# A change to a kernel

A Trainium2 kernel in raw Bass. Each change is traced through the code before it is run; then its result is given, and at the end why.

## The inputs

From the reference program:

~~~python
kernel_name = 'mk_gnn_preln_d4_gnn_r32_6e41b1'
~~~

The reference program's inputs, by name, type and shape:

~~~text
x: float32 [3125, 64]
src: int32 [103125]
dst: int32 [103125]
edge_attr_64: float32 [103125, 64]
edge_weight: float32 [103125]
edge_weight_n2: float32 [103125]
L0_gnn_W: float32 [64, 64]
L0_gnn_b: float32 [64]
L0_gnn_eps: float32 []
L1_gnn_W: float32 [64, 64]
L1_gnn_b: float32 [64]
L2_gnn_W: float32 [64, 64]
L2_gnn_b: float32 [64]
L2_gnn_deg_coeff: float32 [2]
L2_gnn_coeff_param: float32 [3]
L2_gnn_scale_param: float32 [1]
L3_gnn_W1: float32 [64, 128]
L3_gnn_b1: float32 [128]
L3_gnn_W2: float32 [128, 64]
L3_gnn_b2: float32 [64]
L3_gnn_bn_gamma: float32 [64]
L3_gnn_bn_beta: float32 [64]
~~~

## The kernel

This version passes the check below. Parts that the changes do not touch are left out, as marked.

~~~python
import numpy as np
import concourse.bass as bass
from concourse import mybir
from contextlib import ExitStack
N = 3125
E = 103125
D = 64
P = 128
HID = 128
NB = -(-N // P)
NP_ = NB * P
GROUP = 8 * P
SPAN = 64
NG = -(-E // GROUP)
NT = -(-E // P)
TPP = 7
WIN = 8
A = 8
BW = -(-N // A)
NPAIR = -(-N // (WIN * 4 * 2))
NWIN = NPAIR * 8
ROWS = A * BW
ROW_BUFS = 4
# ... lines 24 to 26 left out
NTP = NT + BATCH + (NT + BATCH) % 2
CHANNELS = 3
# ... lines 29 to 32 left out
RING = 5
COUNT_BUFS = 10
MOST = 2048
def gnn(nc, x_in, src_g, dst_g, src_t, dst_t, dst_n, ew_t, ew2_t, edge_attr,
        w0T, b0, eps0, w1T, b1, w2, b2, deg_coeff, coeff_param, scale_param,
        w3a, b3a, w3b, b3b, bn_gamma, bn_beta, out):
    f32, bf16, f16, i32 = mybir.dt.float32, mybir.dt.bfloat16, mybir.dt.float16, mybir.dt.int32
    ALU, ACT, AX = mybir.AluOpType, mybir.ActivationFunctionType, mybir.AxisListType
    ds = bass.ds
    ctx = ExitStack()
    with ctx:
# ... lines 44 to 51 left out
        count = nc.dram_tensor("count", [NP_, NP_], f16)
# ... lines 53 to 68 left out
        ident = sb("ident", [P, P])
# ... lines 70 to 83 left out
        xc = sb("xc", [P, NB, D])
# ... lines 85 to 88 left out
        deg_rows = sb("deg_rows", [NB, P])
        inv_row = sb("inv_row", [NB, P])
        idx = sb("idx", [P, ROW_BUFS, 8], i32)
        pass_room = sb("pass_room", [P, ROW_BUFS * 8 * D + 2 * 8 * 2 * D + 2 * 8 * SPAN])
        in_window = sb("in_window", [P, 4, BATCH, WIN], f16)
        lhs_words, rhs_words = (4 * BATCH * n // 2 for n in (CHANNELS * A * WIN, BW + 1))
        visit_room = sb("visit_room", [P, lhs_words + rhs_words])
        stage = sb("stage", [P, 4, BW])
        deg_parts = sb("deg_parts", [D, NWIN])
        deg_sel = sb("deg_sel", [D, WIN])
        deg_out = sb("deg_out", [NWIN // 4, 4, WIN])
# ... lines 100 to 104 left out
        many = sb("many", [NB, P])
        many_blocks = sb("many_blocks", [NB, 1])
        gather_i = sb("gather_i", [1, 1], i32)
# ... lines 108 to 113 left out
        coef = sb("coef", [P, 24])
        zero_h = sb("zero_h", [P, P], f16)
        zeros = sb("zeros", [P, BW + 1])
        arena = sb("arena", [P, max(NP_ + 4 * RING * BW, NTP * CHANNELS * A // 2, 8 * NP_ // 2)])
        rows_words, msg_words = ROW_BUFS * 8 * D, 2 * 8 * 2 * D
        rows_in = pass_room[:, 0:rows_words].rearrange("p (s n) -> p s n", s=ROW_BUFS)
        msg_ea = pass_room[:, rows_words:rows_words + msg_words].rearrange("p (s t n) -> p s t n", s=2, t=8)
        onehot = pass_room[:, rows_words + msg_words:rows_words + msg_words + 8 * SPAN]
        window_lhs = visit_room[:, 0:lhs_words].bitcast(f16).rearrange("p (k t n) -> p k t n", k=4, t=BATCH)
        window_rhs = visit_room[:, lhs_words:].bitcast(f16).rearrange("p (k t n) -> p k t n", k=4, t=BATCH)
        def prep(n, dt=f32):
            v = arena[:, n * TPP * P:(n + 1) * TPP * P]
            return v if dt == f32 else v.bitcast(dt)
        edge_values = arena[:, 0:NTP * CHANNELS * A // 2].bitcast(f16).rearrange("p (c a t) -> p c a t", c=CHANNELS, a=A)
        acc_flat = acc[:, :]
        x_flat, h_flat, xc_flat = (t[:, :, :].rearrange("p b d -> p (b d)") for t in (x, h, xc))
        inv_bc = arena[:, 0:NP_]
        rings = arena[:, NP_:NP_ + 4 * RING * BW].rearrange("p (r s w) -> p r s w", r=4, s=RING)
        base_in, pos_t, clamp_t, neg_t = (rings[:, r] for r in range(4))
        tile_words = NP_ // 2
        count_tiles = [room[:, n * tile_words:(n + 1) * tile_words].bitcast(f16)
                       for room, n in [(visit_room, n) for n in range(2)] + [(pass_room, n) for n in range(3)]
                       + [(arena, n) for n in range(5)]]
        sums = arena[:, 5 * tile_words:5 * tile_words + NP_]
        h_parts = arena[:, 5 * tile_words + NP_:6 * tile_words + NP_].bitcast(f16).rearrange("p (b c) -> p b c", b=NB)
        unit = arena[:, 0:NP_].rearrange("p (b c) -> p b c", b=NB)
        hT = hT_all[0:D, :]
        unit_hi = hT_all[:, 0:NP_ // 2].bitcast(f16)
        unit_lo = hT_all[:, NP_ // 2:NP_].bitcast(f16)
        unit_hi_lo = arena[:, 2 * RING * BW + NP_:2 * RING * BW + NP_ + NP_ // 2].bitcast(f16)
        stage_count = stage[:, :, :].bitcast(f16)[0:D, :, 0:BW]
        hidden = rows_in[:, 0:2, :]
        win_ps = pb("win_ps", [P, 2, 512])
        agg_ps = pb("agg_ps", [P, 2, 512])
        misc = pb("misc", [P, 4, 512])
# ... lines 149 to 154 stand in the diff
                 "iota_made bounds_ok ranges_ok ident_ok rhs_ones zero_ok prep_sp_z prep_sp "
                 "tables_ok var_ready std_ready h_ready table_st tr_ready tr_taken z_ready mm_ready "
                 "idx_ready idx_copied msg_ready oh_ready agg_done pass_done "
                 "in_window_ok visit_ready visit_done win_done staged deg_parts_ok "
                 "deg_mm deg_copied deg_st deg_ld rdeg_ok "
                 "wh_ready norm2_ready norm_ready inv_ready inv_tr inv_copied inv_st inv_ld "
                 "cos_ready pn_ready sub_done clamp_ready tb_ready gain_ready prop_done prop_taken "
                 "prop_tr hid_ready hid_act out_ready out_act bn_var bn_std bn_done bn_tr "
                 "pool_ranges most_ready most_mm one_ready one_mm h_scaled "
                 "x_ready out_st dve_seq act_seq gp_seq count_pad many_ok many_mm gather_ok acc_cleared "
# ... lines 165 to 173 left out
        count_ld = [sem(f"count_ld{i}") for i in range(COUNT_BUFS)]
        base_ld = [sem(f"base_ld{i}") for i in range(RING)]
        block = ctx.enter_context(nc.Block())
        HALF = [NG - NG // 2, NG // 2]
# ... lines 178 to 182 left out
        def masked(eng, value, mask):
            low = nc.s_assert_within(value & mask, 0, mask, skip_runtime_bounds_check_because="it is masked")
            return eng.snap(low)
        def load_ranges(eng, regs, it, groups):
            eng.reg_load(regs[0:10 * groups], ranges[0:1, ds(it * 10, 10 * groups)])
# ... lines 188 to 190 left out
        def window_ranges(engine, k, link):
            lo_bc, hi_bc = prep(6)[0:NG, 0:NT], prep(7)[0:NG, 0:NT]
            lo_cand, end_cand = window_slots(k)
            row = window_row[:, 2 * k:2 * k + 2]
            link(engine.tensor_scalar(row[:, 0:1], row_of[:, :], 4.0 * WIN, float(k * WIN), ALU.mult, ALU.add))
# ... lines 196 to 216 left out
        def load_choice(eng):
            eng.wait_ge(s["gather_ok"], 1)
            return eng.value_load(gather_i[0:1, 0:1], min_val=0, max_val=NB * P * P)
        @block.sync
        def _(sp):
# ... lines 222 to 228 left out
            for n, a in enumerate((deg_coeff, coeff_param, scale_param, eps0)):
                at = (0, 2, 5, 6)[n]
                sp.dma_start(coef[:, at:at + a.shape[1]], a.partition_broadcast(P)).then_inc(s["coef_in"], 16)
# ... lines 232 to 235 left out
            for d, n, g in ((tile_lo_d, 6, group_lo), (tile_hi_d, 7, group_hi)):
                sp.dma_start(prep(n), d[:].rearrange("(o t) -> o t", o=1).partition_broadcast(P)).then_inc(s["bounds_ld"], 16)
                sp.dma_start(g[:, :], d[0:NG * 8].rearrange("(g t) -> g t", t=8)).then_inc(s["bounds_ld"], 16)
# ... lines 239 to 248 left out
            def load_ea(it, half, use):
                sp.wait_ge(group_done[half], use + 1)
                sp.dma_start(msg_ea[:, half, :, D:2 * D], edges_of(it).rearrange("(p t) d -> p t d", p=P)).then_inc(ea_in[half], 16)
# ... lines 252 to 261 left out
            for k in range(4):
                sp.dma_start(base_T[NWIN * WIN + k * rows:NWIN * WIN + (k + 1) * rows, :].rearrange("r (a b) -> (r a) b", a=A),
                             zeros[0:rows * A, 0:BW]).then_inc(stage_st[k], 16)
                sp.dma_start(count[NWIN * WIN + k * rows:NWIN * WIN + (k + 1) * rows, 0:ROWS].rearrange("r (a b) -> r a b", a=A),
                             zeros[0:rows * A, :].bitcast(f16)[:, 0:BW]).then_inc(stage_st[k], 16)
            sp.dma_start(count[:, ROWS:NP_].rearrange("(b p) n -> p b n", p=P),
                         bc(zeros[:, :].bitcast(f16)[:, 0:NP_ - ROWS], 1, NB)).then_inc(s["count_pad"], 16)
            sp.dma_start(deg_d[NWIN * WIN:NP_].rearrange("(o n) -> o n", o=1), zeros[0:1, 0:NP_ - NWIN * WIN]).then_inc(s["deg_st"], 16)
# ... lines 270 to 276 left out
            def store_windows(it, first, end):
                for k in range(first, end):
                    sp.wait_ge(s["staged"], it * 4 + k + 3)
                    sp.dma_start(base_T[ds(it * 32 + k * WIN, WIN), :].rearrange("d (a b) -> a d b", a=A),
                                 stage[D:P, k, :]).then_inc(stage_st[k], 16)
                    sp.dma_start(count[ds(it * 32 + k * WIN, WIN), 0:ROWS].rearrange("d (a b) -> a d b", a=A),
                                 stage_count[:, k, :]).then_inc(stage_st[k], 16)
            def feed_group(it, m, quad):
                store_windows(it, 0, 1)
                if not isinstance(it, int) or it + AHEAD + ROW_BUFS < NG:
# ... lines 287 to 291 left out
            last_quad = (NG - AHEAD - ROW_BUFS) // ROW_BUFS
            with sp.Fori(0, last_quad) as i:
# ... lines 294 to 297 left out
            for it in range(2 * NPAIR + 2, NG):
                load_ea(it, it % 2, it // 2)
            sp.wait_ge(s["deg_copied"], 1)
            sp.dma_start(deg_d[0:NWIN * WIN].rearrange("(j w d) -> w j d", j=4, d=WIN), deg_out[:, :, :]).then_inc(s["deg_st"], 16)
            sp.wait_ge(s["deg_st"], 32)
            sp.dma_start(deg_rows[:, :], deg_d[:].rearrange("(b p) -> b p", p=P)).then_inc(s["deg_ld"], 16)
            gather = load_choice(sp)
            def load_count(layer, q, k):
                first = layer == 1 and isinstance(q, int) and q < COUNT_BUFS
                sp.wait_ge(s["count_used"], NB + COUNT_BUFS if first else layer * NB + q + 1)
                sp.dma_start_transpose(count_tiles[k], count[:, ds(q * P, P)]).then_inc(count_ld[k], 16)
            for k in range(4):
                sp.wait_ge(stage_st[k], 32 * (2 * NPAIR + 1))
            sp.wait_ge(s["count_pad"], 16)
            with sp.If(gather > 0):
                store_table(1)
            with sp.Else():
                count_loop(sp, lambda q, k, use: load_count(0, q, k))
                sp.sem_inc(s["table_st"], 16)
                for q in range(COUNT_BUFS // 2):
                    load_count(1, q, q)
            clamped = load_clamped(sp)
            with sp.If(clamped > 0):
                sp.wait_ge(s["inv_copied"], 1)
                sp.dma_start(inv_norm_d[:].rearrange("(b p) -> b p", p=P), inv_row[:, :]).then_inc(s["inv_st"], 16)
                sp.wait_ge(s["inv_st"], 16)
                sp.dma_start(inv_bc, inv_norm_d[:].rearrange("(o n) -> o n", o=1).partition_broadcast(P)).then_inc(s["inv_ld"], 16)
            with sp.Fori(0, A) as a:
                for k in range(NB):
                    sp.wait_ge(s["gain_ready"], a * NB + k + 1)
                    sp.dma_start(base_in[:, k % RING, :], base_T[k * P:(k + 1) * P, ds(a * BW, BW)]).then_inc(base_ld[k % RING], 16)
            sp.wait_ge(s["prop_done"], A * NB + RING)
            with sp.If(gather > 0):
                store_table(3)
            with sp.Else():
                for q in range(COUNT_BUFS // 2, COUNT_BUFS):
                    load_count(1, q, q)
                with sp.Fori(1, NB // COUNT_BUFS) as i:
                    for k in range(COUNT_BUFS):
                        load_count(1, i * COUNT_BUFS + k, k)
                for q in range(NB // COUNT_BUFS * COUNT_BUFS, NB):
                    load_count(1, q, q % COUNT_BUFS)
                sp.sem_inc(s["table_st"], 16)
# ... lines 341 to 345 left out
        def _(gp):
            acc_i = acc_flat.bitcast(i32)
            nc.gpsimd.iota(row_of_i[:, :], [[0, 1]], base=0, channel_multiplier=1).then_inc(s["iota_made"], 1)
            nc.gpsimd.iota(acc_i[:, 0:NP_], [[1, NP_]], base=0, channel_multiplier=0).then_inc(s["iota_made"], 1)
            gp.sem_inc(s["tb_ready"], RING)
            steps = [0]
            def link(ins):
                steps[0] += 1
                ins.then_inc(s["gp_seq"], 1)
                gp.wait_ge(s["gp_seq"], steps[0])
# ... lines 356 to 359 left out
            gp.sem_inc(s["pool_ranges"], 1)
# ... lines 361 to 363 left out
            def gather_rows(p, it, buf, ready, signal, **add):
                gp.wait_ge(ready, max(p - 1, 0) * NG + it + 1 if isinstance(it, int) else gp.snap(groups, min_val=0) + 1)
# ... lines 366 to 373 left out
            def gather_pass(p):
                def one(it, half, use):
                    gp.wait_ge(group_done[half], HALF[half] * p + 1 + use)
                    nc.gpsimd.tensor_copy(idx[:, half, :], src_group[:, ds(it * 8, 8)]).then_inc(s["idx_copied"], 1)
# ... lines 378 to 393 left out
            clamped = load_clamped(gp)
            with gp.If(clamped > 0):
                with gp.Fori(0, A) as a:
                    for k in range(NB):
                        gp.wait_ge(base_ld[k % RING], (a * (NB // RING) + k // RING + 1) * 16)
                        gp.wait_ge(s["clamp_ready"], a * NB + k + 1)
                        nc.gpsimd.tensor_tensor(base_in[:, k % RING, :], base_in[:, k % RING, :],
                                                clamp_t[:, k % RING, :], ALU.mult).then_inc(s["tb_ready"], 1)
# ... lines 402 to 404 left out
        def _(act):
            done = [0]
            def link(ins):
                done[0] += 1
                ins.then_inc(s["act_seq"], 1)
                act.wait_ge(s["act_seq"], done[0])
            act.sem_inc(s["staged"], 2)
# ... lines 412 to 415 left out
            for m in range(ROW_BUFS):
                nc.scalar.copy(idx[:, m, :], src_group[:, m * 8:(m + 1) * 8]).then_inc(s["idx_ready"], 1)
            std(0)
            act.wait_ge(s["prep_sp_z"], 1)
            for v in (prep(5)[:, 0:NT], coef[:, 7:8]):
                link(nc.scalar.activation(v, v, ACT.Abs))
                link(nc.scalar.activation(v, v, ACT.Exp, scale=-1.0))
                link(nc.scalar.activation(v, v, ACT.Ln, bias=1.0))
            nc.scalar.activation(coef[:, 2:5], coef[:, 2:5], ACT.Exp).then_inc(s["prep_sp"], 1)
            def take_transposed(n):
                for q in range(TR_GROUPS):
                    w = min(4, NB - 4 * q) * P
                    act.wait_ge(s["tr_ready"], n * TR_GROUPS + q + 1)
                    nc.scalar.copy(hT[:, q * 512:q * 512 + w], misc[0:D, q % 3, 0:w]).then_inc(s["tr_taken"], 1)
            take_transposed(0)
            def relu_group(m, quad, last=False):
                act.wait_ge(row_in[m], quad * P + P)
                act.wait_ge(group_done[m % 2], quad * 2 + m // 2 + 1)
                nc.scalar.activation(msg_ea[:, m % 2, :, 0:D], rows_in[:, m, :].rearrange("p (t d) -> p t d", d=D),
                                     ACT.Relu).then_inc(s["msg_ready"], 1)
                if not last:
                    nc.scalar.copy(idx[:, m, :], src_group[:, ds(quad * (8 * ROW_BUFS) + 8 * (ROW_BUFS + m), 8)]).then_inc(s["idx_ready"], 1)
            def take_windows(it, first, end):
                for k in range(first, end):
                    act.wait_ge(s["win_done"], it * 4 + k + 1)
                    nc.scalar.copy(deg_parts[:, ds(it * 4 + k, 1)], win_ps[0:D, k % 2, BW:BW + 1])
                    act.wait_ge(stage_st[k], it * 32 + 32)
                    nc.scalar.copy(stage_count[:, k, :], win_ps[0:D, k % 2, 0:BW])
                    nc.scalar.copy(stage[D:P, k, :], win_ps[D:P, k % 2, 0:BW]).then_inc(s["staged"], 1)
            def finish_group(it, m, quad):
                take_windows(it, 0, 1)
                later = isinstance(it, int) and it + AHEAD + ROW_BUFS >= NG
                relu_group((m + AHEAD) % ROW_BUFS, quad + (m + AHEAD) // ROW_BUFS, later)
                take_windows(it, 1, 4)
            for it in range(AHEAD):
                relu_group(it, 0)
            last_quad = (NG - AHEAD - ROW_BUFS) // ROW_BUFS
            with act.Fori(0, last_quad) as i:
                for m in range(ROW_BUFS):
# ... lines 455 to 464 stand in the diff
                    if layer == 0:
                        take_transposed(1)
                with act.Else():
                    if layer == 0:
                        act.sem_inc(s["tr_taken"], TR_GROUPS)
                    for j in range(0, 7, 2):
                        act.wait_ge(s["sum_done"], layer * 7 + j + 1)
                        w = sum_ps[j].shape[-1]
                        nc.scalar.copy(sums[:, j * 512:j * 512 + w], sum_ps[j]).then_inc(s["sums_ready"], 1)
# ... lines 474 to 479 left out
            clamped = load_clamped(act)
            with act.If(clamped > 0):
                take_transposed(3)
                act.wait_ge(s["inv_tr"], 1)
                nc.scalar.copy(inv_row[:, :], misc[0:NB, 3, 0:P]).then_inc(s["inv_copied"], 1)
                with act.Fori(0, A) as a:
                    for k in range(NB):
                        n = a * NB + k
                        act.wait_ge(s["cos_ready"], n + 1)
                        act.wait_ge(s["prop_done"], n + 1)
                        nc.scalar.activation(pos_t[:, k % RING, :], cos_ps[k % RING], ACT.Relu, scale=coef[:, 12:13])
                        nc.scalar.activation(neg_t[:, k % RING, :], cos_ps[k % RING], ACT.Relu, scale=coef[:, 13:14]).then_inc(s["pn_ready"], 1)
                    act.wait_ge(s["prop_done"], a * NB + NB + RING)
                    nc.scalar.copy(acc_flat[0:D, ds(a * BW, BW)], prop_ps).then_inc(s["prop_taken"], 1)
            with act.Else():
                for q in range(TR_GROUPS):
                    at, w = q * 512, min(4, NB - 4 * q) * P
# ... lines 497 to 509 stand in the diff
                w = min(4, NB - 4 * q) * P
                act.wait_ge(s["hid_ready"], q + 1)
                if q >= 2:
                    act.wait_ge(s["out_ready"], q - 1)
                nc.scalar.activation(hidden[:, q % 2, 0:w], misc[:, q % 2, 0:w], ACT.Relu, bias=b3a_c[:, :]).then_inc(s["hid_act"], 1)
                act.wait_ge(s["out_ready"], q + 1)
                nc.scalar.activation(hT[:, q * 512:q * 512 + w], misc[0:D, 2 + q % 2, 0:w], ACT.Identity, bias=col64[:, 0:1]).then_inc(s["out_act"], 1)
# ... lines 517 to 519 left out
        def _(dve):
            done = [0]
            def link(ins):
                done[0] += 1
                ins.then_inc(s["dve_seq"], 1)
                dve.wait_ge(s["dve_seq"], done[0])
# ... lines 526 to 530 left out
            v.memset(window_rhs[:, :, :, BW:BW + 1], 1.0)
            v.memset(dst_tile[:, NT:NTP], float(NOWHERE))
# ... lines 533 to 535 left out
            link(v.tensor_copy(iota_node[:, :], acc_flat.bitcast(i32)[:, 0:NP_]))
            v.tensor_copy(iota_bw[:, :], iota_node[:, 0:BW])
            v.memset(agg_ps[:, :, :], 0.0)
            link(v.tensor_scalar(ident[:, :], iota_node[:, 0:P], row_of[:, :], None, ALU.is_equal))
            v.tensor_copy(ident_h[:, :], ident[:, :])
            v.memset(acc_flat, 0.0)
            v.tensor_reduce(deg_sel[:, :], ident[0:D, 0:D].rearrange("p (a d) -> p d a", d=WIN), AX.X, ALU.add).then_inc(s["ident_ok"], 1)
            dve.wait_ge(s["dst_nat_in"], 16)
            nat = prep(0, i32).rearrange("p (t e) -> p t e", t=TPP)
            v.tensor_reduce(tile_lo[:, :], nat, AX.X, ALU.min)
            v.tensor_reduce(tile_hi[:, :], nat, AX.X, ALU.max).then_inc(s["bounds_ok"], 1)
            def layernorm_relu(n):
                link(v.tensor_reduce(stat[:, 0, :], x[:, :, :], AX.X, ALU.add))
# ... lines 549 to 555 left out
                v.scalar_tensor_tensor(h[:, :, :], xc[:, :, :], 0.0, bc(stat[:, 3, :], 2, D), ALU.max, ALU.mult).then_inc(s["h_ready"], 1)
# ... lines 557 to 575 left out
            v.tensor_copy(coef[:, 7:8], coef[:, 5:6]).then_inc(s["prep_sp_z"], 1)
# ... lines 577 to 585 left out
            v.tensor_reduce(base_most[:, 0:1], cut, AX.X, ALU.max).then_inc(s["most_ready"], 1)
# ... lines 587 to 626 left out
            dve.sem_inc(s["ranges_ok"], 1)
# ... lines 628 to 638 left out
            for a in range(A):
                last = v.tensor_scalar(edge_values[:, 0, a, 0:NT], chunk_h[:, :], float(a), None, ALU.is_equal)
            link(last)
            for c in range(2):
                link(v.tensor_tensor(edge_values[:, 1 + c, :, 0:NT], edge_values[:, 0, :, 0:NT], bc(base_parts[:, c, :], 1, A), ALU.mult))
            dve.sem_inc(s["gain_ready"], RING)
# ... lines 645 to 654 left out
            def take_agg(rows):
                total = acc_flat[0:rows, ds(dve.snap(prev, min_val=0, max_val=NP_), SPAN)]
                dve.wait_ge(s["agg_done"], aggs)
                return v.tensor_tensor(total, total, agg_ps[0:rows, 0, 0:SPAN], ALU.add)
            def onehots(it, first, end, rows):
                with dve.Fori(first, end, SPAN) as b:
                    take_agg(rows)
                    v.tensor_tensor(onehot[:, :].rearrange("p (t n) -> p t n", t=8), bc(iota_node[:, ds(b, SPAN)], 1, 8),
                                    bc(dst_group[:, ds(it * 8, 8)], 2, SPAN), ALU.is_equal).then_inc(s["oh_ready"], 1)
                    dve.reg_mov(prev, b)
                    dve.reg_add(aggs, aggs, 1)
            def window_visits(it, k, first, end):
                with dve.Fori(first, end, BATCH) as t:
                    dve.wait_ge(s["visit_done"], used[k])
                    v.tensor_tensor(in_window[:, k, :, :], bc(iota_node[:, ds(it * 32 + k * WIN, WIN)], 1, BATCH),
                                    bc(dst_tile[:, ds(t, BATCH)], 2, WIN), ALU.is_equal).then_inc(s["in_window_ok"], 1)
                    for j in range(BATCH):
                        v.tensor_scalar(window_rhs[:, k, j, 0:BW], iota_bw[:, :], src_mod[:, ds(t + j, 1)], None, ALU.is_equal)
                    dve.wait_ge(s["in_window_ok"], visit)
                    v.tensor_tensor(window_lhs[:, k, :, :].rearrange("p t (c d) -> p t c d", d=WIN),
                                    bc(edge_values[:, :, :, ds(t, BATCH)].rearrange("p c a t -> p t (c a)"), 3, WIN),
                                    bc(in_window[:, k, :, :], 2, CHANNELS * A), ALU.mult).then_inc(s["visit_ready"], 1)
                    dve.reg_add(visit, visit, 1)
                    dve.reg_mov(used[k], visit)
            def group(p, it, r, windows):
# ... lines 680 to 685 stand in the diff
                n_pairs = NPAIR if p == 0 else NG // 2
                with dve.Fori(0, n_pairs) as i:
                    r = load_ranges(dve, regs, i * 2, 2)
                    for m in range(2):
# ... lines 690 to 705 stand in the diff
            v.reciprocal(rdeg[:, :], rdeg[:, :])
            dve.wait_ge(s["mm_ready"], 1)
            node_ps = misc_flat[:, 0:NB * D].rearrange("p (b d) -> p b d", d=D)
            link(v.tensor_tensor(xc[:, :, :], node_ps, bc(b_bc[:, 0, :], 1, NB), ALU.add))
            link(v.scalar_tensor_tensor(x_flat, xc_flat, 0.0, x_flat, ALU.max, ALU.add))
            dve.wait_ge(s["table_st"], 16)
            layernorm_relu(1)
            gather = load_choice(dve)
            def source_sums(layer):
                with dve.If(gather > 0):
                    v.memset(acc_flat[0:D, :], 0.0).then_inc(s["acc_cleared"], 1)
                    dve.wait_ge(s["acc_cleared"], layer + 1)
                    edge_pass(layer + 1)
                    v.memset(sums[D:P, :], 0.0)
                    if layer == 0:
                        dve.wait_ge(s["tr_taken"], 2 * TR_GROUPS)
                        v.tensor_tensor(sums[0:D, :], acc_flat[0:D, 0:NP_], hT, ALU.add).then_inc(s["sums_ready"], 7)
                    else:
                        v.tensor_copy(sums[0:D, :], acc_flat[0:D, 0:NP_]).then_inc(s["sums_ready"], 7)
                with dve.Else():
                    v.tensor_copy(h_parts[:, :, 0:D], h[:, :, :]).then_inc(s["parts_seq"], 1)
                    dve.wait_ge(s["parts_seq"], 2 * layer + 1)
                    v.tensor_tensor(xc[:, :, :], h[:, :, :], h_parts[:, :, 0:D], ALU.subtract).then_inc(s["parts_seq"], 1)
                    dve.wait_ge(s["parts_seq"], 2 * layer + 2)
                    v.tensor_scalar(h_parts[:, :, D:P], xc[:, :, :], float(MOST), None, ALU.mult).then_inc(s["parts_ready"], 1)
                    if layer == 0:
                        def own(q, k, use):
                            dve.wait_ge(count_ld[k], count_loads(k, 0, use))
                            diagonal = count_tiles[k][:, ds(q * P, P)]
                            v.tensor_tensor(diagonal, diagonal, ident_h[:, :], ALU.add).then_inc(s["diag_ok"], 1)
                        count_loop(dve, own)
                    for j in range(1, 7, 2):
                        dve.wait_ge(s["sum_done"], layer * 7 + j + 1)
                        v.tensor_copy(sums[:, j * 512:(j + 1) * 512], sum_ps[j]).then_inc(s["sums_ready"], 1)
            source_sums(0)
            dve.wait_ge(s["mm_ready"], 2)
            link(v.tensor_tensor(xc[:, :, :], node_ps, bc(rdeg[:, :], 2, D), ALU.mult))
            link(v.tensor_tensor(xc[:, :, :], xc[:, :, :], bc(b_bc[:, 1, :], 1, NB), ALU.add))
# ... lines 744 to 750 left out
            v.tensor_reduce(stat[:, 0, :], xc[:, :, :], AX.X, ALU.add).then_inc(s["norm2_ready"], 1)
# ... lines 752 to 755 left out
            v.tensor_reduce(short[:, :], stat[:, 0, :], AX.X, ALU.add).then_inc(s["short_ok"], 1)
            dve.wait_ge(s["short_mm"], 1)
            v.tensor_copy(short_i[:, :], win_ps[0:1, 0, 0:1]).then_inc(s["clamp_ok"], 1)
            def clamp(a, k):
                dve.wait_ge(s["tb_ready"], a * NB + k + 1)
                v.tensor_scalar(clamp_t[:, k % RING, :], inv_bc[:, ds(a * BW, BW)], stat[:, 2, k:k + 1], 1.0 / COS_EPS,
                                ALU.mult, ALU.min).then_inc(s["clamp_ready"], 1)
            def combine(a, k):
                dve.wait_ge(s["pn_ready"], a * NB + k + 1)
                pos = pos_t[:, k % RING, :]
                v.tensor_tensor(pos, pos, neg_t[:, k % RING, :], ALU.subtract).then_inc(s["sub_done"], 1)
                dve.wait_ge(s["tb_ready"], a * NB + k + 1 + RING)
                dve.wait_ge(s["sub_done"], a * NB + k + 1)
                v.tensor_tensor(pos, pos, base_in[:, k % RING, :], ALU.mult).then_inc(s["gain_ready"], 1)
            def weigh(a, k):
                dve.wait_ge(s["pn_ready"], a * NB + k + 1)
                pos = pos_t[:, k % RING, :]
                v.scalar_tensor_tensor(pos, cos_ps[k % RING], coef[:, 17:18], pos, ALU.mult, ALU.add).then_inc(s["sub_done"], 1)
            def gain(a, k):
                dve.wait_ge(base_ld[k % RING], (a * (NB // RING) + k // RING + 1) * 16)
                dve.wait_ge(s["sub_done"], a * NB + k + 1)
                pos = pos_t[:, k % RING, :]
                v.tensor_tensor(pos, pos, base_in[:, k % RING, :], ALU.mult).then_inc(s["gain_ready"], 1)
            clamped = load_clamped(dve)
# ... lines 780 to 788 left out
            with dve.Else():
                v.tensor_scalar(stat[:, 3, :], stat[:, 2, :], UNIT, None, ALU.mult).then_inc(s["unit_ready"], 1)
                dve.wait_ge(s["unit_ready"], 1)
                for half in (unit[:, :, 0:D], unit[:, :, D:P]):
                    v.tensor_tensor(half, h[:, :, :], bc(stat[:, 3, :], 2, D), ALU.mult).then_inc(s["unit_ready"], 1)
                v.tensor_scalar(xc_flat, h_flat, coef[:, 18:19], None, ALU.mult)
                for q in range(TR_GROUPS):
# ... lines 796 to 798 left out
                    v.tensor_tensor(unit_lo[:, at:at + w], misc[:, q % 3, 0:w], unit_hi[:, at:at + w], ALU.subtract).then_inc(s["unit_done"], 1)
# ... lines 800 to 825 left out
        def _(pe):
            mm = nc.tensor.matmul
            for half in range(2):
                pe.sem_inc(group_done[half], 1)
            pe.sem_inc(s["agg_done"], 1)
            pe.sem_inc(s["visit_done"], 1)
            pe.sem_inc(s["prop_done"], RING)
            pe.wait_ge(s["ident_ok"], 1)
            def transpose_nodes(n):
                for q in range(TR_GROUPS):
                    if n * TR_GROUPS + q >= 3:
                        pe.wait_ge(s["tr_taken"], n * TR_GROUPS + max(q - 2, 0))
                    for b in range(4 * q, min(4 * q + 4, NB)):
                        last = nc.tensor.transpose(misc[0:D, q % 3, (b % 4) * P:(b % 4 + 1) * P], h[:, b, :], ident[:, :])
                    last.then_inc(s["tr_ready"], 1)
            def node_product(w):
                for b in range(NB):
                    last = mm(misc_flat[:, b * D:(b + 1) * D], lhsT=hT[:, b * P:(b + 1) * P], rhs=w[:, :], start=True, stop=True)
                last.then_inc(s["mm_ready"], 1)
# ... lines 845 to 847 left out
            nc.tensor.transpose(misc[0:1, 3, 0:P], base_most[:, 0:1], ident[:, :]).then_inc(s["most_mm"], 1)
            pe.wait_ge(s["one_ready"], 1)
            mm(misc[:, 3, P:P + 1], lhsT=ones_row[:, :], rhs=base_most[0:1, 1:2], start=True, stop=True).then_inc(s["one_mm"], 1)
            pe.wait_ge(s["weights_in"], 16 * 15)
            pe.sem_inc(s["count_used"], COUNT_BUFS)
# ... lines 853 to 858 left out
            def window_visits(it, k, first, end):
                bank = win_ps[:, k % 2, 0:BW + 1]
                zero_row = zeros[:, 0:(BW + 1) // 2].bitcast(f16)
                pe.wait_ge(s["staged"], it * 4 + k + 1)
                mm(bank, lhsT=zero_h[:, :], rhs=zero_row, start=True, stop=False)
                with pe.Fori(first, end, BATCH) as _t:
                    pe.wait_ge(s["visit_ready"], visit)
                    for j in range(BATCH):
                        rhs = window_rhs[:, k, j, :]
                        mm(bank, lhsT=window_lhs[:, k, j, 0:P], rhs=rhs, start=False, stop=False)
                        last = mm(bank[D:P], lhsT=window_lhs[:, k, j, P:P + D], rhs=rhs, start=False, stop=False)
                    last.then_inc(s["visit_done"], 1)
                    pe.reg_add(visit, visit, 1)
                mm(bank[:, 0:1], lhsT=zero_h[:, :], rhs=zero_h[:, 0:1], start=False, stop=True).then_inc(s["win_done"], 1)
            def group(p, it, half, use, r, windows):
                rows = P if p == 0 else D
                with pe.Fori(r[0], r[1], SPAN) as _b:
                    if p == 0:
                        pe.wait_ge(s["msg_ready"], it + 1)
                        pe.wait_ge(ea_in[half], use * 16 + 16)
                    else:
                        pe.wait_ge(gather_in[half], use * P + P * (HALF[half] * (p - 1) + 1))
                    pe.wait_ge(s["oh_ready"], aggs)
                    for j in range(8):
                        lhsT = msg_ea[:, half, j, :] if p == 0 else rows_in[:, half, j * D:(j + 1) * D]
                        last = mm(agg_ps[0:rows, 0, 0:SPAN], lhsT=lhsT, rhs=onehot[:, j * SPAN:(j + 1) * SPAN],
                                  start=j == 0, stop=j == 7)
                    last.then_inc(s["agg_done"], 1)
                    pe.reg_add(aggs, aggs, 1)
                mm(misc[0:1, 3, 0:1], lhsT=zero_h[:, 0:1], rhs=zero_h[:, 0:1], start=True, stop=True).then_inc(group_done[half], 1)
# ... lines 889 to 911 stand in the diff
            def source_sums(layer):
                with pe.If(gather > 0):
                    if layer == 0:
                        pe.wait_ge(s["h_ready"], 2)
                        transpose_nodes(1)
                    edge_pass(layer + 1)
                with pe.Else():
                    if layer == 0:
                        pe.sem_inc(s["tr_ready"], TR_GROUPS)
                    pe.wait_ge(s["parts_ready"], layer + 1)
                    pe.wait_ge(s["tr_taken"], (2, 4)[layer] * TR_GROUPS)
                    for j in range(7):
                        w = sum_ps[j].shape[-1]
                        mm(sum_ps[j], lhsT=zero_h[:, :], rhs=zeros[:, 0:w // 2].bitcast(f16), start=True, stop=False)
                    def product(q, k, use):
                        if layer == 0:
                            pe.wait_ge(s["diag_ok"], q + 1)
                        else:
                            pe.wait_ge(count_ld[k], count_loads(k, 1, use))
                        for j in range(7):
                            w = sum_ps[j].shape[-1]
                            last = mm(sum_ps[j], lhsT=h_parts[:, ds(q, 1), :].rearrange("p o m -> p (o m)"),
                                      rhs=count_tiles[k][:, j * 512:j * 512 + w], start=False, stop=False)
                        last.then_inc(s["count_used"], 1)
                    count_loop(pe, product)
                    for j in range(7):
                        mm(sum_ps[j][:, 0:1], lhsT=zero_h[:, :], rhs=zero_h[:, 0:1], start=False, stop=True).then_inc(s["sum_done"], 1)
                pe.wait_ge(s["sums_ready"], 7 * layer + 7)
            source_sums(0)
            for b in range(NB):
                last = mm(misc_flat[:, b * D:(b + 1) * D], lhsT=sums[:, b * P:(b + 1) * P], rhs=w1[:, :], start=True, stop=True)
            last.then_inc(s["mm_ready"], 1)
            pe.wait_ge(s["h_ready"], 3)
            transpose_nodes(2)
            pe.wait_ge(s["tr_taken"], 3 * TR_GROUPS)
# ... lines 947 to 953 stand in the diff
                mm(prop_ps, lhsT=wh[:, k, :], rhs=pos_t[:, k % RING, :], start=k == 0, stop=k == NB - 1).then_inc(s["prop_done"], 1)
            pe.sem_inc(s["prop_taken"], 1)
            clamped = load_clamped(pe)
            with pe.If(clamped > 0):
                transpose_nodes(3)
                pe.wait_ge(s["tr_taken"], 4 * TR_GROUPS)
                nc.tensor.transpose(misc[0:NB, 3, 0:P], stat[:, 2, :], ident[:, :]).then_inc(s["inv_tr"], 1)
                pe.wait_ge(s["inv_copied"], 1)
                pe.wait_ge(s["h_scaled"], 1)
                with pe.Fori(0, A) as a:
                    for step in range(NB + 3):
                        if step < NB:
# ... lines 966 to 972 stand in the diff
                    if q >= 3:
                        pe.wait_ge(s["tr_taken"], 3 * TR_GROUPS + q - 2)
                        pe.wait_ge(s["unit_done"], q - 2)
                    for b in range(4 * q, min(4 * q + 4, NB)):
                        last = nc.tensor.transpose(misc[:, q % 3, (b % 4) * P:(b % 4 + 1) * P], unit[:, b, :], ident[:, :])
# ... lines 978 to 993 stand in the diff
            source_sums(1)
            for q in range(TR_GROUPS):
                w = min(4, NB - 4 * q) * P
                if q >= 2:
                    pe.wait_ge(s["hid_act"], q - 1)
                mm(misc[:, q % 2, 0:w], lhsT=w3[:, :], rhs=sums[:, q * 512:q * 512 + w], start=True, stop=False)
                mm(misc[:, q % 2, 0:w], lhsT=w3ea[D:P, :], rhs=acc_flat[D:P, q * 512:q * 512 + w], start=False, stop=True).then_inc(s["hid_ready"], 1)
# ... lines 1001 to 1003 left out
                mm(misc[0:D, 2 + q % 2, 0:w], lhsT=w3o[:, :], rhs=hidden[:, q % 2, 0:w], start=True, stop=True).then_inc(s["out_ready"], 1)
            pe.wait_ge(s["bn_done"], 1)
            for b in range(NB):
                last = nc.tensor.transpose(misc_flat[:, b * D:(b + 1) * D], acc_flat[0:D, b * P:(b + 1) * P], ident[0:D, 0:D])
            last.then_inc(s["bn_tr"], 1)
def _by_group(a, pad=None):
    whole = (NG - 1) * GROUP
    tail = a[E - GROUP:].copy()
# ... lines 1012 to 1014 left out
    return np.ascontiguousarray(full.reshape(NG, P, 8).transpose(1, 0, 2).reshape(P, NG * 8))
# ... lines 1016 to 1054 left out
~~~

## The check

Each version is built for the chip and then run in the instruction-level simulator with its race detector on. The run must end, and the outputs must be finite and agree with the reference within bounds. A version can fail by a data race, a semaphore race, a deadlock, NaN or inf, wrong values, a read of memory that it has not written, or a refusal by the build. The simulator fills memory that was never written with NaN and refuses most reads of bytes that still belong to an earlier tile.

## Change 1, to the kernel above

~~~diff
--- before.py
+++ after.py
@@ -149,6 +149,7 @@
         misc_flat = misc[:, :, :].rearrange("p a b -> p (a b)")
         cos_ps = [win_ps[:, 0, 0:BW], win_ps[:, 1, 0:BW], agg_ps[:, 0, 0:BW], agg_ps[:, 1, 0:BW], misc[:, 3, 0:BW]]
         prop_ps = misc[0:D, 2, 0:BW]
+        prop_banks = misc[0:D, 1:3, 0:BW]
         sum_ps = [win_ps[:, 0, :], win_ps[:, 1, :], agg_ps[:, 0, :], agg_ps[:, 1, :], misc[:, 0, :], misc[:, 1, :],
                   misc[:, 2, 0:NP_ - 6 * 512]]
         names = ("dst_nat_in edges_in tiles_in coef_in weights_in nodes_in bounds_st bounds_ld ranges_st ranges_ld "
@@ -455,10 +456,10 @@
                     finish_group(i * ROW_BUFS + m, m, i)
             for it in range(last_quad * ROW_BUFS, 2 * NPAIR):
                 finish_group(it, it % ROW_BUFS, it // ROW_BUFS)
+            act.wait_ge(s["deg_mm"], 1)
+            nc.scalar.copy(deg_out[:, :, :].rearrange("w j d -> w (j d)"), win_ps[0:NWIN // 4, 0, 0:4 * WIN]).then_inc(s["deg_copied"], 1)
             for it in range(2 * NPAIR + AHEAD, NG):
                 relu_group(it % ROW_BUFS, it // ROW_BUFS, True)
-            act.wait_ge(s["deg_mm"], 1)
-            nc.scalar.copy(deg_out[:, :, :].rearrange("w j d -> w (j d)"), win_ps[0:NWIN // 4, 0, 0:4 * WIN]).then_inc(s["deg_copied"], 1)
             gather = load_choice(act)
             def take_sums(layer):
                 with act.If(gather > 0):
@@ -497,13 +498,19 @@
                     act.wait_ge(s["tr_ready"], 3 * TR_GROUPS + q + 1)
                     nc.scalar.copy(unit_hi[:, at:at + w], misc[:, q % 3, 0:w])
                     nc.scalar.copy(unit_hi_lo[0:D, at:at + w], misc[0:D, q % 3, 0:w]).then_inc(s["tr_taken"], 1)
-                with act.Fori(0, A) as a:
-                    for k in range(NB):
-                        act.wait_ge(s["cos_ready"], a * NB + k + 1)
-                        act.wait_ge(s["prop_done"], a * NB + k + 1)
-                        nc.scalar.activation(pos_t[:, k % RING, :], cos_ps[k % RING], ACT.Relu, scale=coef[:, 16:17]).then_inc(s["pn_ready"], 1)
-                    act.wait_ge(s["prop_done"], a * NB + NB + RING)
-                    nc.scalar.copy(acc_flat[0:D, ds(a * BW, BW)], prop_ps).then_inc(s["prop_taken"], 1)
+                def positive(a, k):
+                    act.wait_ge(s["cos_ready"], a * NB + k + 1)
+                    act.wait_ge(s["prop_done"], a * NB + k + 1)
+                    nc.scalar.activation(pos_t[:, k % RING, :], cos_ps[k % RING], ACT.Relu, scale=coef[:, 16:17]).then_inc(s["pn_ready"], 1)
+                for k in range(3):
+                    positive(0, k)
+                with act.Fori(0, A // 2) as i:
+                    for half in range(2):
+                        a = i * 2 + half
+                        for k in range(3, NB + 3):
+                            positive(a, k)
+                        act.wait_ge(s["prop_done"], a * NB + NB + RING)
+                        nc.scalar.copy(acc_flat[0:D, ds(a * BW, BW)], prop_banks[:, half, :]).then_inc(s["prop_taken"], 1)
             std(3)
             take_sums(1)
             for q in range(TR_GROUPS):
@@ -680,6 +687,12 @@
                 onehots(it, r[0], r[1], P if p == 0 else D)
                 for k in range(4 if windows else 0):
                     window_visits(it, k, r[2 + 2 * k], r[3 + 2 * k])
+            def check_degrees():
+                dve.wait_ge(s["deg_ld"], 16)
+                link(v.tensor_scalar(many[:, :], deg_rows[:, :], float(MOST), None, ALU.is_gt))
+                v.tensor_reduce(many_blocks[:, :], many[:, :], AX.X, ALU.add).then_inc(s["many_ok"], 1)
+                dve.wait_ge(s["many_mm"], 1)
+                v.tensor_copy(gather_i[:, :], win_ps[0:1, 1, P:P + 1]).then_inc(s["gather_ok"], 1)
             def edge_pass(p):
                 rows = P if p == 0 else D
                 dve.reg_mov(prev, NP_)
@@ -690,16 +703,13 @@
                         group(p, i * 2 + m, r[m], p == 0)
                 for it in range(2 * n_pairs, NG):
                     group(p, it, load_ranges(dve, regs, it, 1)[0], False)
+                if p == 0:
+                    check_degrees()
                 take_agg(rows).then_inc(s["pass_done"], 1)
                 dve.wait_ge(s["pass_done"], p + 1)
             edge_pass(0)
             dve.wait_ge(s["tr_taken"], TR_GROUPS)
             v.scalar_tensor_tensor(hT, hT, coef[0:D, 15:16], acc_flat[0:D, 0:NP_], ALU.mult, ALU.add).then_inc(s["z_ready"], 1)
-            dve.wait_ge(s["deg_ld"], 16)
-            link(v.tensor_scalar(many[:, :], deg_rows[:, :], float(MOST), None, ALU.is_gt))
-            v.tensor_reduce(many_blocks[:, :], many[:, :], AX.X, ALU.add).then_inc(s["many_ok"], 1)
-            dve.wait_ge(s["many_mm"], 1)
-            v.tensor_copy(gather_i[:, :], win_ps[0:1, 1, P:P + 1]).then_inc(s["gather_ok"], 1)
             v.tensor_scalar(w1[D:P, :], w1[D:P, :], 1.0 / MOST, None, ALU.mult)
             v.tensor_scalar(w3[D:P, :], w3[D:P, :], 1.0 / MOST, None, ALU.mult)
             link(v.tensor_scalar(rdeg[:, :], win_ps[:, 1, 0:NB], 1.0, None, ALU.add))
@@ -889,23 +899,29 @@
                 if windows:
                     for k in range(4):
                         window_visits(it, k, r[2 + 2 * k], r[3 + 2 * k])
+            def sum_degrees():
+                pe.wait_ge(s["staged"], 2 + NWIN)
+                for j in range(4):
+                    w = NWIN // 4
+                    last = mm(win_ps[0:w, 0, j * WIN:(j + 1) * WIN], lhsT=deg_parts[:, j * w:(j + 1) * w], rhs=deg_sel[:, :], start=True, stop=True)
+                last.then_inc(s["deg_mm"], 1)
+            def sum_many():
+                pe.wait_ge(s["many_ok"], 1)
+                nc.tensor.transpose(win_ps[:, 1, 0:NB], deg_rows[:, :], ident[0:NB, 0:NB])
+                mm(win_ps[0:1, 1, P:P + 1], lhsT=many_blocks[:, :], rhs=many_blocks[:, :], start=True, stop=True).then_inc(s["many_mm"], 1)
             def edge_pass(p):
                 n_pairs = NPAIR if p == 0 else NG // 2
                 with pe.Fori(0, n_pairs) as i:
                     r = load_ranges(pe, regs, i * 2, 2)
                     for m in range(2):
                         group(p, i * 2 + m, m, i, r[m], p == 0)
+                if p == 0:
+                    sum_degrees()
                 for it in range(2 * n_pairs, NG):
+                    if p == 0 and it == NG - 1:
+                        sum_many()
                     group(p, it, it % 2, it // 2, load_ranges(pe, regs, it, 1)[0], False)
             edge_pass(0)
-            pe.wait_ge(s["staged"], 2 + NWIN)
-            for j in range(4):
-                w = NWIN // 4
-                last = mm(win_ps[0:w, 0, j * WIN:(j + 1) * WIN], lhsT=deg_parts[:, j * w:(j + 1) * w], rhs=deg_sel[:, :], start=True, stop=True)
-            last.then_inc(s["deg_mm"], 1)
-            pe.wait_ge(s["many_ok"], 1)
-            nc.tensor.transpose(win_ps[:, 1, 0:NB], deg_rows[:, :], ident[0:NB, 0:NB])
-            mm(win_ps[0:1, 1, P:P + 1], lhsT=many_blocks[:, :], rhs=many_blocks[:, :], start=True, stop=True).then_inc(s["many_mm"], 1)
             pe.wait_ge(s["z_ready"], 1)
             node_product(w0)
             gather = load_choice(pe)
@@ -947,7 +963,7 @@
             node_product(w2s)
             pe.wait_ge(s["short_ok"], 1)
             mm(win_ps[0:1, 0, 0:1], lhsT=short[:, :], rhs=short[:, :], start=True, stop=True).then_inc(s["short_mm"], 1)
-            def propagate(a, k, wh):
+            def propagate(a, k, wh, prop_ps):
                 if k == 0:
                     pe.wait_ge(s["prop_taken"], a + 1)
                 pe.wait_ge(s["gain_ready"], a * NB + k + 1 + RING)
@@ -966,7 +982,7 @@
                             mm(cos_ps[step % RING], lhsT=hT[:, step * P:(step + 1) * P], rhs=hT[:, ds(a * BW, BW)],
                                start=True, stop=True).then_inc(s["cos_ready"], 1)
                         if step >= 3:
-                            propagate(a, step - 3, xc)
+                            propagate(a, step - 3, xc, prop_ps)
             with pe.Else():
                 pe.wait_ge(s["unit_ready"], 3)
                 for q in range(TR_GROUPS):
@@ -978,16 +994,25 @@
                     last.then_inc(s["tr_ready"], 1)
                 pe.wait_ge(s["tr_taken"], 4 * TR_GROUPS)
                 pe.wait_ge(s["unit_done"], TR_GROUPS)
-                with pe.Fori(0, A) as a:
-                    for step in range(NB + 3):
-                        if step < NB:
-                            for half, last_half in ((unit_hi, False), (unit_lo, True)):
-                                last = mm(cos_ps[step % RING], lhsT=unit_hi_lo[:, step * P:(step + 1) * P],
-                                          rhs=half[:, ds(a * BW, BW)], start=not last_half, stop=last_half)
-                            last.then_inc(s["cos_ready"], 1)
-                        if step >= 3:
-                            propagate(a, step - 3, xc)
-            pe.wait_ge(s["prop_taken"], A + 1)
+                def cosines(a, k):
+                    for half, last_half in ((unit_hi, False), (unit_lo, True)):
+                        last = mm(cos_ps[k % RING], lhsT=unit_hi_lo[:, k * P:(k + 1) * P],
+                                  rhs=half[:, ds(a * BW, BW)], start=not last_half, stop=last_half)
+                    last.then_inc(s["cos_ready"], 1)
+                for k in range(3):
+                    cosines(0, k)
+                pe.sem_inc(s["prop_taken"], 1)
+                with pe.Fori(0, A // 2) as i:
+                    for half in range(2):
+                        a = i * 2 + half
+                        after = masked(pe, a + 1, A - 1)
+                        for k in range(NB):
+                            propagate(a, k, xc, prop_banks[:, half, :])
+                            cosines(a if k + 3 < NB else after, (k + 3) % NB)
+            with pe.If(clamped > 0):
+                pe.wait_ge(s["prop_taken"], A + 1)
+            with pe.Else():
+                pe.wait_ge(s["prop_taken"], A + 2)
             for b in range(NB):
                 last = nc.tensor.transpose(misc_flat[:, b * D:(b + 1) * D], acc_flat[0:D, b * P:(b + 1) * P], ident[0:D, 0:D])
             last.then_inc(s["prop_tr"], 1)
~~~

### Trace

1. Hunks in diff order.
   - `prop_banks = misc[0:D, 1:3, 0:BW]`: misc banks 1 and 2.
   - ACT: the `deg_mm` wait and the `deg_out` copy move ahead of the tail `relu_group` calls.
   - ACT, unclamped branch: three `positive` calls, then a loop of A//2 trips with two halves, `positive` running three steps ahead into `pos_t`, and the copy from `prop_banks`.
   - DVE: `check_degrees` (`deg_ld`, `many_ok`, `many_mm`, `gather_ok`) moves into `edge_pass(0)`, before the last `take_agg`.
   - PE: `sum_degrees` goes after the pair loop, `sum_many` before group NG-1.
   - PE: `propagate` takes its output bank; the unclamped loop becomes `cosines`/`propagate` with a masked `after`; one extra `prop_taken` increment; final waits of A+1 or A+2.

2. Numbers: NB = 25, NP_ = 3200, NG = 101, NPAIR = 49 (pairs cover groups 0..97), NWIN = 392, BW = 391, A = 8, RING = 5, COUNT_BUFS = 10, tile_words = 1600.

3. Can the early degree sum hang? PE waits `staged` >= 2 + 392 = 394. ACT starts it at 2 and adds one per window, and `finish_group(97)` ends with `take_windows(it, 1, 4)`, reaching 394 before ACT waits on `deg_mm`. PE gives `deg_mm` before group 98, so the moved ACT wait is met. Window results in win_ps bank 0 have been copied by then.

4. Can `sum_many` before group 100 hang? `many_ok` needs `deg_ld`. SP first runs `load_ea(100, 0, 50)`, which waits `group_done[0]` >= 51: 1 + the 50 even groups 0..98, reached before PE stops at `sum_many`. `deg_copied` has come from ACT. DVE must first issue group 100's onehots, and its first `take_agg` needs only group 99's sum, done on PE. A second SPAN trip in group 100 would wait on an aggregation behind `sum_many`. With destinations in order, 1024 edges at 33 per node cover about 31 nodes, below 64, so one trip. The lines giving the range are left out, so this stays a conditional risk.

5. Banks in this part: `sum_many` writes win_ps bank 1, last read by ACT before `staged` 394. ACT's `deg_out` copy reads bank 0, a different bank. DVE reads bank 1 after `many_mm`, and the `rdeg` read follows in DVE order. No conflict arises here.

6. What did the old place of `gather_ok` order? It followed `take_agg(...)` with `dve.wait_ge(s["pass_done"], p + 1)`, thus all PE aggregation. Now it needs only `many_mm`, which PE posts before group 100's matmuls. SP does `load_choice(sp)`, waits `stage_st` and `count_pad`, and, with no degree above 2048, enters the Else branch. `load_count(0, q, k)` waits `count_used` >= q + 1, and PE raised that to 10 at the start with `pe.sem_inc(s["count_used"], COUNT_BUFS)`.

7. Where do those loads land? `pass_room` holds rows_in at words 0..2047, msg_ea at 2048..4095 and onehot at 4096..4607. Count tiles 2, 3 and 4 are words 0..1599, 1600..3199 and 3200..4799 of it. Group 100 reads `msg_ea[:, 0, j, :]` (2048..3071) and `onehot` on PE after `many_mm`. SP's transposing DMAs write these same bytes after `gather_ok`. Is there another edge? SP's last `group_done` wait was 51, which is group 98. `stage_st` and `count_pad` concern stores only, and the printed `load_count` has no wait on `agg_done` or `pass_done`. The body of `count_loop` is left out, but the printed callback carries the load's own wait. On the printed lines the write and the PE reads are unordered. ACT's relu of group 100, which reads rows_in slot 0 (words 0..511), is equally unordered with tile 2.

8. Propagation counts: `prop_taken` is 1 + 1 before the loop, so pass a, waiting for a + 1, needs a - 1 copies. That is right for two alternating banks. Pass 0 passes at 2 >= 1, pass 4 needs 3 copies, pass 7 needs 6. The end wait A + 2 = 10 is 2 + 8 copies. The clamped branch keeps bank 2 and A + 1.

9. Ring reuse: `cosines` n+3 uses the slot of n-2, and `propagate` n has already waited for gain n, so both readers are finished. NB is a multiple of 5, so step 25 lands in slot 0 as `cos_ps[0]`. ACT writing `pos_t` for n waits `prop_done` >= n + 1, so product n-5 is complete. The loop does not hang. `misc` bank 1 is free after `tr_taken` 28 and `unit_done`.

10. Last trip: a = 7, `after` = masked 8 & 7 = 0, so three surplus cosines (n = 200, 201, 202) run, and ACT writes `pos_t` slots 0..2 again. The last comes after `propagate(7, 24)`. SP waits only `prop_done` >= A * NB + RING = 205, met by that product, then calls `load_count(1, q, q)` for q = 5..9. Their `count_used` wait of 35 is met since layer 0.

11. Those tiles are arena words 0..7999. `pos_t` starts at 3200 + 1955 = 5155; slot 2 is words 5937..6327, inside count tile 8 (4800..6399). ACT's surplus write waits for `cos_ready` 203, which PE posts after the product that released SP. SP never waits for `pn_ready` or `prop_taken`. The surplus matmul also reads `unit_hi_lo` from word 7110, inside tile 9 (6400..7999). Formerly no cosine or `pos_t` write followed the last product. This is a second unordered pair, independent of graph order.

12. Ranking: the group 100 overlap in `pass_room` is met first, the arena overlap later; both are missing orderings on every schedule, even where timing keeps the values right. A hang needs a wide last group and is unlikely. The forecast is a data race, first between SP's count-tile DMAs and the last edge group's reads.

Verdict before the run: it fails with a data race (chance of passing: 7 in 100).

### Result

The version failed with a data race.

~~~text
RaceCondition: Single-core race (core 0)
WRITE(pass_room) without proper synchronization with prior op READ(pass_room) which is Activation instruction #1394, but this WRITE is only synchronized with Activation instructions through #1393. The current op is SDMA packets on HWDGE queue of SP (qSPDynamicHW) engines 0,1,2,3,4,5,6,7,8,9,10,11,12,13,14,15 (#1037 on engine 0).
Prior Instruction I-2076 : ACT Activation wait:S[group_done0]>=51 out=[dt.float32@pass_room_set+2048:[[5120, 128], [128, 8], [1, 64]]] in=[dt.float32@pass_room_set:[[5120, 128], [1, 512]], 0, 1, 0] func=ActivationFunctionType.Relu  update:S[msg_ready]++1
Current Instruction I-608 :  SP DmaTransposeAnt out=[dt.float16@pass_room_set:[[10240, 128], [1, 3200]]] in=[dt.float16@count_set:R[SP_tmp_606][[3200, 3200], [1, 128]]] tile_src_rows=16 tile_src_cols=128  update:S[count_ld2]+=16
~~~

## Trying a fix

Step 7 found it: the count_ld2 transpose writes tile 2 of pass_room, unordered with the Relu behind group_done0 >= 51, group 100's. SP needs pass_done, the old gate before gather_ok. Step 11's arena overlap is the same slip; prop_tr orders SP after the surplus work in both branches.

~~~diff
--- before.py
+++ after.py
@@ -311,4 +311,5 @@
                 sp.wait_ge(stage_st[k], 32 * (2 * NPAIR + 1))
             sp.wait_ge(s["count_pad"], 16)
+            sp.wait_ge(s["pass_done"], 1)
             with sp.If(gather > 0):
                 store_table(1)
@@ -328,5 +329,5 @@
                     sp.wait_ge(s["gain_ready"], a * NB + k + 1)
                     sp.dma_start(base_in[:, k % RING, :], base_T[k * P:(k + 1) * P, ds(a * BW, BW)]).then_inc(base_ld[k % RING], 16)
-            sp.wait_ge(s["prop_done"], A * NB + RING)
+            sp.wait_ge(s["prop_tr"], 1)
             with sp.If(gather > 0):
                 store_table(3)
~~~

DVE posts pass_done after waiting for every aggregation, which follows group 100's Relu. PE posts prop_tr after prop_taken reaches 10, and ACT's last copy follows all surplus pos_t writes, which follow the surplus cosines. Neither wait depends on a later SP step, so a deadlock is unlikely. The remaining risk lies in left-out users of the reused space and in the tail group's range before sum_many. Chance of passing: 86 in 100.

The patched version passed the check.

The run confirms that the patched version passes; it was not run on a chip. Both faults are cured, but `pass_done` holds back every layer-0 load, though only tiles 2 to 4 lie in `pass_room`: their overlap with group 100 is given up. A wait in `load_count` for those tiles would be narrower. The surplus work stands in the unclamped branch alone, so the clamped branch does not need the wait on `prop_tr`. No run tested the `prop_tr` line alone.

## Why change 1 failed

The deciding rule, from the code and the message, is that no semaphore edge joins the read to the write. Before the change two edges did. `gather_ok` came after `dve.wait_ge(s["pass_done"], p + 1)`, and SP's wait on `deg_copied` followed ACT's tail `relu_group` calls until the `deg_out` copy moved ahead of them. A chip lacks that edge too, so the DMA could overwrite the rows before the relu reads them; whether timing hides it was not run.

The trace in hindsight. The forecast was right. Steps 6 and 7 decided it: the early `gather_ok`, the `load_count` wait already met, and the overlap with `pass_room`. Step 7 led with PE's reads of `msg_ea` and `onehot`, but also named the reported pair, "ACT's relu of group 100, which reads rows_in slot 0". Step 1 notes that the `deg_out` copy moved and step 4 names `deg_copied`, but no step says that its old place had also ordered that pair.

Step 4 rested on left-out range lines and assumed ordered destinations; the patched version keeps `sum_many` in that place, so its hang did not occur there. Step 7 also rested on the left-out `count_loop` body. The second fault, of steps 10 and 11, was not reached by the message. The first try mended it together with the first, so no run showed it by itself.

To carry over. When a readiness signal is moved ahead of the last group of a pass, list every engine that waits on it and check which buffers still read by that group they then overwrite. The old, later place may have been the only ordering.
